# A change to a kernel

A Trainium2 kernel in raw Bass. Each change is traced through the code before it is run; then its result is given, and at the end why.

## The inputs

From the reference program:

~~~python
kernel_name = 'mk_macaron_d2_jaxref_r8_d09a91'
~~~

The reference program's inputs, by name, type and shape:

~~~text
L0_attn_x: float32 [2, 1024, 128]
L0_attn_W_Q: float32 [128, 128]
L0_attn_W_K: float32 [128, 128]
L0_attn_W_V: float32 [128, 128]
L0_attn_W_O: float32 [128, 128]
L0_ffn_Wg: float32 [128, 8]
L0_ffn_W_in: float32 [8, 128, 512]
L0_ffn_W_out: float32 [8, 256, 128]
L1_attn_ln1_g: float32 [128]
L1_attn_ln1_b: float32 [128]
L1_attn_in_W: float32 [128, 256]
L1_attn_in_b: float32 [256]
L1_attn_dw_W: float32 [128, 1, 3]
L1_attn_dw_b: float32 [128]
L1_attn_dt_W: float32 [128, 128]
L1_attn_dt_b: float32 [128]
L1_attn_b_W: float32 [128, 128]
L1_attn_b_b: float32 [128]
L1_attn_c_W: float32 [128, 128]
L1_attn_c_b: float32 [128]
L1_attn_a_log: float32 [128]
L1_attn_d_skip: float32 [128]
L1_attn_out_W: float32 [128, 128]
L1_attn_out_b: float32 [128]
L1_attn_ln2_g: float32 [128]
L1_attn_ln2_b: float32 [128]
L1_attn_f1_W: float32 [128, 256]
L1_attn_f1_b: float32 [256]
L1_attn_f2_W: float32 [256, 128]
L1_attn_f2_b: float32 [128]
L1_ffn_w_ln1: float32 [128]
L1_ffn_Wq: float32 [128, 1024]
L1_ffn_Wkva: float32 [128, 48]
L1_ffn_Wkvb: float32 [16, 512]
L1_ffn_Wo: float32 [1024, 128]
L1_ffn_w_ln2: float32 [128]
L1_ffn_Wgate: float32 [128, 8]
L1_ffn_expert_bias: float32 [8]
L1_ffn_Wg: float32 [8, 128, 64]
L1_ffn_Wu: float32 [8, 128, 64]
L1_ffn_Wd: float32 [8, 64, 128]
L1_ffn_sWg: float32 [1, 128, 64]
L1_ffn_sWu: float32 [1, 128, 64]
L1_ffn_sWd: float32 [1, 64, 128]
~~~

## The kernel

This version passes the check below. Parts that the changes do not touch are left out, as marked.

~~~python
import functools
from contextlib import ExitStack
import numpy as np
import concourse.bass as bass
from concourse import mybir
F32 = mybir.dt.float32
F16 = mybir.dt.float16
BF16 = mybir.dt.bfloat16
ALU = mybir.AluOpType
ACT = mybir.ActivationFunctionType
AX = mybir.AxisListType
P = 128
B, S, D = 2, 1024, 128
# ... lines 14 to 17 left out
H = 16
QUAD = 4
NQ = H // QUAD
NN = B * NQ
KT = S // P
HD0 = D // H
# ... lines 24 to 26 left out
ROPE, NOPE, LAT = 32, 32, 16
# ... lines 28 to 34 left out
def diagonal_steps(base, both):
    return ([((p, base, 0, 512),) for p in range(2)]
            + [((p, base + 1, 0, 384), (p, base + 3, 384, 128)) for p in range(2)]
            + [((0, base + 2, 0, 256), (1, base + 2, 256, 256))])
SCORES = tuple(tuple([((p, kt, 0, 512),) for kt in range(4 * ph) for p in range(2)] + diagonal_steps(4 * ph, ph))
               for ph in range(2))
def unit_steps(ph):
    q = 4 * ph
    return tuple([tuple((p, q + i, q + i, 1, i * P, 0) for i in range(4)) for p in range(2)]
                 + [((p, q + 1, q, 1, 0, 1), (p, q + 3, q, 3, P, 1)) for p in range(2)]
                 + [tuple((p, q + 2, q, 2, 256 * p, 1) for p in range(2))]
                 + [((p, i, 0, 4, 0, 2),) for i in range(4, 4 * ph + 4) if ph for p in range(2)])
UNITS = (unit_steps(0), unit_steps(1))
def group_of_step(ph, i):
    return min(i // 2, len(SCORES[ph]) // 2)
NGRP = tuple(len(x) // 2 + 1 for x in SCORES)
def group_pieces(ph, g):
    return [(kt, off if g < NGRP[ph] - 1 else 0, w) for p, kt, off, w in SCORES[ph][2 * g] if p == 0]
def masked(ph, g):
    return g >= NGRP[ph] - 3
NG = sum(NGRP)
NPR = 4
# ... lines 57 to 63 stand in the diff
            "lath": 1.02, "latl": 1.22, "rot": 7.6, "ffl": 0.6, "ffe": 0.6, "ffm": 1.3}
    LAND = {"crow": 2.2, "send": 2.5, "put": 3.0, "kput": 2.5}
    def __init__(self, latent):
        self.latent = latent
        self.needs, self.streams, self.frees = {}, {}, {}
        self.build()
        self.simulate()
    def add(self, eng, stream, task, *needs):
        self.needs[task] = [x for x in needs if x is not None]
        self.streams.setdefault((eng, stream), []).append(task)
        return task
    def build(self):
        lat, add = self.latent, self.add
        if lat:
            self.prologue_latent()
        else:
            self.prologue_plain()
        for n in range(NN):
            b = n // NQ
            for ph in range(2):
                for i in range(len(UNITS[ph])):
                    u = add("PE", "un", ("un", n, ph, i), ("put", n), ("kput", b) if lat else None)
                    r = add("DVE", "red", ("red", n, ph, i), u)
                    self.frees[u] = [r]
                add("DVE", "m4", ("m4", n, ph), r, ("turn", n - 1, ph) if n else None)
                tn = add("PE", "turn", ("turn", n, ph), ("m4", n, ph))
                self.frees[tn] = [add("DVE", "ct", ("ct", n, ph), tn, ("crow", n - 1, ph) if n else None)]
                add("SP", "crow", ("crow", n, ph), ("ct", n, ph))
                for i in range(len(SCORES[ph])):
                    g = group_of_step(ph, i)
                    old = self.group_before(group(n, ph, g) - NPR)
                    s = add("PE", "sc", ("sc", n, ph, i), ("crow", n, ph))
                    extra = None
                    if lat and n == 0 and ph == 0 and g in (1, 2):
                        extra = ("ffm", 2 * g - 1)
                    x = add("ACT", "exp", ("exp", n, ph, i), s, ("pv",) + old if old else None, extra)
                    self.frees[s] = [x]
                    if i % 2 == 0 and i + 1 < len(SCORES[ph]):
# ... lines 102 to 114 stand in the diff
                self.frees[s] = [add("DVE", "add", ("add", n, ph), s, ("ffm", 3) if lat else None)]
            if not lat:
                add("POOL", "vs", ("vs", n), ("vc", b), ("pv", n - 2, 1, NGRP[1] - 1) if n >= 2 else None)
    def prologue_plain(self):
        add = self.add
        for b in range(B):
            for w in range(2):
                q = add("PE", "pre", ("qk", b, w))
                h = add("ACT", "pre", ("qkh", b, w), q)
                self.frees[q] = [h, add("DVE", "pre", ("qkl", b, w), h)]
            v = add("PE", "pre", ("val", b))
            self.frees[v] = [add("ACT", "pre", ("vc", b), v)]
            add("SP", "put", ("send", b), ("qkl", b, 1))
            for m in range(b * NQ, b * NQ + NQ):
                add("SP", "put", ("put", m), ("send", b), ("put", m - 2) if m >= 2 else None)
    def prologue_latent(self):
        add = self.add
# ... lines 132 to 134 left out
        add("DVE", "pre", ("xql", 0), ("xqh", 0))
        add("DVE", "pre", ("xql", 1), ("xqh", 1))
        add("DVE", "pre", ("wql", 0), ("wqh", 0))
        for b in range(B):
            q = add("PE", "pre", ("key", b))
            m = add("DVE", "pre", ("km", b), q)
            h = add("ACT", "pre", ("kh", b), q)
            lo = add("DVE", "pre", ("kl", b), h)
            self.frees[q] = [m, lo]
            r = add("POOL", "pre", ("krot", b), m)
            add("SP", "kput", ("kput", b), r, lo)
            if not b:
                v = add("PE", "pre", ("val", 0))
                self.frees[v] = [add("ACT", "pre", ("vc", 0), v)]
                for t in (2, 3):
                    add("ACT", "pre", ("xqh", t))
                    add("POOL", "pre", ("xql", t), ("xqh", t))
# ... lines 152 to 155 left out
        for m in range(NN):
            bt = []
            for kind in range(3):
                q = add("PE", "bld", ("bld", m, kind), ("xql", 1 if m < NQ else 3), ("wql", 0))
                if kind < 2:
                    bt.append(add("DVE", "bt", ("bt", m, kind), q, ("rot", m - 1) if m else None))
                    self.frees[q] = [bt[-1]]
                else:
                    h = add("ACT", "lath", ("lath", m), q, ("send", m - 1) if m else None)
                    self.frees[q] = [add("DVE", "latl", ("latl", m), h)]
            add("POOL" if m else "DVE", "rot", ("rot", m), bt[-1], ("send", m - 1) if m else None)
            add("SP", "put", ("send", m), ("rot", m), ("latl", m), ("put", m - 2) if m >= 2 else None)
            add("SP", "put", ("put", m), ("send", m), ("sc", m - 4, 1, len(SCORES[1]) - 1) if m >= 4 else None)
    @staticmethod
    def group_before(g):
# ... lines 171 to 173 left out
        return (n, 0, g) if g < NGRP[0] else (n, 1, g - NGRP[0])
    @staticmethod
    def phase_before(n, ph, kind):
        return (kind, n, 0) if ph else (kind, n - 1, 1) if n else None
    def cost(self, task):
        kind = task[0]
        if kind in ("sc", "exp"):
# ... lines 181 to 186 left out
        if kind == "pv":
            return sum(x[2] for x in group_pieces(*task[2:4])) * 0.0017
        if kind in ("un", "red"):
# ... lines 190 to 195 left out
        if kind == "val" and self.latent:
            return 1.2
        if kind == "vc" and self.latent:
            return 0.4
        if task == ("rot", 0):
            return 3.6
        return self.COST[kind]
    MODE = {"sc": 1, "un": 1, "pv": 2}
    def priority(self, eng, task, t):
        kind = task[0]
        if eng == "PE":
# ... lines 207 to 213 left out
            elif kind == "un":
                if units >= 2 or lead > 4:
                    return None
                v = (1.9 if lead <= 2 else 2.1) + units
            elif kind == "pv":
                g = group(*task[1:])
                e = self.at["exp"]
                ahead = group(e[1], e[2], group_of_step(e[2], e[3])) - g
                v = 2.5 if ahead >= 3 else 3.5
            elif kind == "bld":
                m = task[1] - self.at["un"][1]
                if m > 2:
                    return None
                v = 1.8 if m <= 1 else 3.2
# ... lines 228 to 241 stand in the diff
    def simulate(self):
        engines = ("PE", "ACT", "DVE", "POOL", "SP")
        self.order = {e: [] for e in engines}
        self.pair, self.owner_before = {}, {}
        self.held, self.last_owner = {}, {}
        self.at = {"un": ("un", 0, 0, 0), "sc": ("sc", 0, 0, 0), "exp": ("exp", 0, 0, 0)}
        self.mode = 0
        heads = {s: 0 for s in self.streams}
        free = {e: 0.0 for e in engines}
        seen, self.start = {}, {}
        left = len(self.needs)
        t = 0.0
        while left:
            for s in ("pair0", "pair1", "pair2", "misc"):
                own = self.held.get(s)
                if own and all(seen.get(x, 1e9) + 0.1 <= t for x in self.frees[own]):
                    del self.held[s]
            for e in engines:
                if free[e] > t:
                    continue
                best = None
                for s, h in heads.items():
                    if s[0] != e or h == len(self.streams[s]):
                        continue
                    task = self.streams[s][h]
                    if any(seen.get(x, 1e9) > t for x in self.needs[task]):
# ... lines 268 to 274 stand in the diff
                    v = self.priority(e, task, t)
                    if v is not None and (best is None or v < best[0]):
                        best = (v, s, task, room)
                if best is None:
                    continue
                _, s, task, room = best
                heads[s] += 1
                left -= 1
                c = self.cost(task)
                if e == "PE":
                    m = self.MODE.get(task[0], 3)
                    c += 0.1 * (m != self.mode)
                    self.mode = m
                if room:
                    r = min(room, key=lambda x: seen.get(self.frees[self.last_owner[x]][-1], 0)
                            if x in self.last_owner else -1.0)
                    self.owner_before[task] = self.last_owner.get(r)
                    self.pair[task] = int(r[4:]) if r != "misc" else None
# ... lines 293 to 298 left out
                seen[task] = t + c + self.LAND.get(task[0], 0.2 if e == "PE" else 0.1)
# ... lines 300 to 311 left out
def build_program(nc, a, out):
    with ExitStack() as ctx:
        def sb(name, shape, dt=F32):
            return ctx.enter_context(nc.sbuf_tensor(name, shape, dt))
        def sem(name):
            return ctx.enter_context(nc.semaphore(name))
# ... lines 318 to 322 left out
        PR = sb("PR", [P, NPR, QUAD, TT])
        VS = sb("VS", [P, 2, KT, QUAD, 32])
        OS = sb("OS", [P, S])
        ON = sb("ON", [P, S])
        RX = sb("RX", [P, S])
# ... lines 328 to 349 left out
        wo0 = sb("wo0", [P, NQ, P])
        wo1 = sb("wo1", [P, NQ, P])
        w_lat = sb("w_lat", [P, NQ, P])
        wq0 = sb("wq0", [P, 3, P])
        w_rt0 = sb("w_rt0", [P, E])
        brow = sb("brow", [P, E])
        colp = sb("colp", [P, 20])
        wqn = HLw[0:32, 0:2048].rearrange("p (h m) -> p h m", h=H)
        wkb = HLw[0:32, 2048:2560].rearrange("p (h m) -> p h m", h=H)
        won = [x[0:32, :].rearrange("p (h m) -> p h m", h=H // 2) for x in (OS, ON)]
        mean_w = sb("mean_w", [P, P])
        identf = sb("identf", [P, P])
        idA = sb("idA", [P, 2, P], BF16)
        maskA = sb("maskA", [P, 2, P], BF16)
        maskB = sb("maskB", [P, 2, P], BF16)
# ... lines 365 to 372 stand in the diff
        M4 = sb("M4", [P, 2, 16])
        CT = sb("CT", [16, 2, P], F16)
        rt = PRf[:, 5120:7680].rearrange("p (n c) -> p n c", n=10)
        ohb = sb("ohb", [P, 256], BF16)
        gT = sb("gT", [P, P])
        def pr_part(o, n):
            return PRf[:, o:o + n]
        NSQ = pr_part(0, 2048).rearrange("p (a t) -> p a t", a=NT)
        NRS = pr_part(2048, 4096).rearrange("p (a b t) -> p a b t", a=NT, b=2)
        GB = pr_part(0, 8192).rearrange("p (a e t) -> p a e t", a=2, e=E)
        GE0 = HLw[:, 0:1536].rearrange("p (a t) -> p a t", a=3)
        HF = HLw[:, 1536:4096].rearrange("p (a t) -> p a t", a=NHF)
        XH, XL = (YA[:, :].bitcast(F16)[:, i * T:(i + 1) * T] for i in range(2))
        QSh = QS[:, :, :].rearrange("p h s -> p (h s)")
        WIH, WIL = (QSh[:, i * 4096:(i + 1) * 4096].rearrange("p (e f) -> p e f", e=E) for i in range(2))
# ... lines 388 to 409 left out
        ps = [ctx.enter_context(nc.psum_tensor(f"ps{i}", [P, 2, TT], F32)) for i in range(4)]
        def bank(i):
            return ps[i // 2][:, i % 2, :]
        OUT, MISC = ps[3][:, 0, :], ps[3][:, 1, :]
        gate_d = nc.dram_tensor("gates", (4, E, T), F32, kind="Internal").ap()
        qk_d = nc.dram_tensor("qk", (B, 2, H, 24, S), F16, kind="Internal").ap()
        q_d = nc.dram_tensor("q", (2, 2, QUAD, 64, S), F16, kind="Internal").ap()
# ... lines 417 to 420 left out
        s_const = sem("s_const")
# ... lines 422 to 428 left out
        s_y1 = sem("s_y1")
        s_rpe, s_rdv, s_rac = sem("s_rpe"), sem("s_rdv"), sem("s_rac")
        s_gw = sem("s_gw")
        s_xh, s_xl = sem("s_xh"), sem("s_xl")
        s_wh, s_wlo = sem("s_wh"), sem("s_wlo")
        s_gg = sem("s_gg")
        s_hf = sem("s_hf")
        s_gb = [sem(f"s_gb{g}") for g in range(4)]
        s_ag, s_ge, s_out = sem("s_ag"), sem("s_ge"), sem("s_out")
        s_hg = sem("s_hg")
        s_zero = sem("s_zero")
        s_cdma = sem("s_cdma")
        s_sc = sem("s_sc")
        s_un = sem("s_un")
        s_exp = sem("s_exp")
# ... lines 444 to 450 stand in the diff
        s_proj = sem("s_proj")
        s_add = sem("s_add")
        s_m4 = sem("s_m4")
        s_turn = sem("s_turn")
        s_ct = sem("s_ct")
        s_vs = sem("s_vs")
        s_qk = sem("s_qk")
        s_qkh = sem("s_qkh")
        s_qkl = sem("s_qkl")
        s_val = sem("s_val")
        s_vc = sem("s_vc")
        s_wqh = sem("s_wqh")
        s_wql = sem("s_wql")
        s_xqh = sem("s_xqh")
# ... lines 465 to 470 left out
        s_krot = sem("s_krot")
# ... lines 472 to 504 left out
        def sp_load(sp):
            sp.dma_start(PRf[:, 0:T].rearrange("p (i d) -> p i d", i=NTT),
                         a["x"].rearrange("(i p) d -> p i d", p=P)).then_inc(s_x0, 16)
            loads = [
                (w_rt0[:, :], a["Wg0"]), (wq0[:, :, :], a["Wqkv0"].rearrange("n p m -> p n m")),
                (wo0[:, :, :], a["WoPad0"].rearrange("g p m -> p g m")),
                (brow[:, :], a["expert_bias"].to_broadcast([P, E])), (colp[:, 0:19], a["cols"]), (colw[:, 0:2], a["colw"]),
                (w_inp[:, :, :], a["in_W"].rearrange("p (c m) -> p c m", c=2)),
                (w_dbc[:, 0, :], a["dt_W"]), (w_dbc[:, 1, :], a["b_W"]), (w_dbc[:, 2, :], a["c_W"]),
                (w_outp[:, :], a["out_W"]),
                (w_f1[:, :, :], a["f1_W"].rearrange("p (c m) -> p c m", c=2)),
                (w_f2[:, :, :], a["f2_W"].rearrange("(c p) m -> p c m", p=P)),
            ]
            for dst, src in loads:
                sp.dma_start(dst, src).then_inc(s_w, 16)
            load_moe_weights(sp)
            for dst, src in ((wqn, a["wqn"]), (wkb, a["wkb"]), (won[0], a["won"][:, 0:H // 2]),
                             (won[1], a["won"][:, H // 2:H])):
                sp.dma_start(dst, src).then_inc(s_wc, 16)
        N_WFIRST = 16 * 13
# ... lines 525 to 534 stand in the diff
            ch.up(pool.memset(lessall[:, :], -1.0))
            ch.up(pool.memset(goon[:, :], 1.0))
            ch.wait()
            pool.affine_select(out=identf[:, :], in_=identf[:, :], compare_op=ALU.not_equal, fill=1.0, base=0,
                               pattern=[[-1, P]], channel_multiplier=1).then_inc(s_const, 1)
            for w in range(2):
                rows = slice(64 * w, 64 * w + 64)
                pool.wait_ge(s_const, 3 * w + 1)
                pool.affine_select(out=idA[rows, :, :], in_=idA[rows, :, :], compare_op=ALU.not_equal, fill=1.0,
                                   base=0, pattern=[[64, 2], [-1, P]], channel_multiplier=1).then_inc(s_const, 1)
                pool.affine_select(out=maskA[rows, :, :], in_=maskA[rows, :, :], compare_op=ALU.is_ge, fill=-BIG,
                                   base=0, pattern=[[64, 2], [-1, P]], channel_multiplier=1).then_inc(s_const, 1)
                pool.affine_select(out=maskB[rows, :, :], in_=maskB[rows, :, :], compare_op=ALU.is_ge, fill=-BIG,
                                   base=0, pattern=[[-64, 2], [1, P]], channel_multiplier=-1).then_inc(s_const, 1)
            pool.wait_ge(s_const, 7)
# ... lines 550 to 560 stand in the diff
            for e in range(E):
                ins = pool.memset(desc[:, e:e + 1], float(E - e))
            pool.memset(epsc[:, 0:1], EPS)
            ins = pool.memset(epsc[:, 1:2], EPS * EPS)
            ins.then_inc(s_const, 1)
        def pe_load(pe):
            pe.wait_ge(s_const, N_CONST)
            pe.wait_ge(s_x0, 16)
            for i in range(NTT):
                ins = pe.transpose(bank(i // 4)[:, (i % 4) * P:(i % 4 + 1) * P],
                                   PRf[:, i * P:(i + 1) * P], identf[:, :])
                if i % 4 == 3:
                    ins.then_inc(s_ld, 1)
        def dve_load(dve):
            for t in range(NT):
# ... lines 576 to 613 left out
        def act_norm(act, k, mode, ch):
# ... lines 615 to 621 left out
            for t in range(NT):
                act.wait_ge(s_var, 4 * k + t + 1)
                act.activation(NRS[:, t, w, :], bank(4 + t), ACT.Ln, bias=epsc[:, w:w + 1],
# ... lines 625 to 630 left out
        def act_first_factor(act, ch):
            ch.wait()
            act.preload_act_table_set(LN_EXP)
            for t in range(NT):
                ch.up(act.activation(NRS[:, t, 0, :], NRS[:, t, 0, :], ACT.Ln, bias=epsc[:, 0:1]))
# ... lines 636 to 643 left out
        def pe_router(pe, r, kn, w, cap):
# ... lines 645 to 655 left out
            ins = pe.transpose(bank(3)[:, 0:P], rt[:, 0, 0:P], identf[:, :])
# ... lines 657 to 768 left out
        def moe_schedule(r):
            plan = moe_plan(r)
            per = len(plan)
            each = per // moe_chunks(r)
            rows = []
            for u in range(NT * per):
                t, i = divmod(u, per)
                chunk = i // each + 2
                rows.append((u, t, plan[i], chunk if t == 0 and i % each == 0 and chunk < moe_chunks(r) else None,
# ... lines 778 to 781 left out
        def pool_moe(pool, r):
            base, per = ag_base(r), len(moe_plan(r))
            for u, t, (n, _, gate, _, _), _, _ in moe_schedule(r):
# ... lines 785 to 788 left out
                pool.wait_ge(s_ge, base + u + 1)
                pool.tensor_tensor(GE0[:, u % 3, :], GE0[:, u % 3, :], GB[:, t % 2, gate, :], ALU.mult).then_inc(s_gg, 1)
        def pe_moe(pe, r):
            base, plan = ag_base(r), moe_plan(r)
            per, (xh, xl) = len(plan), moe_parts(r)
# ... lines 794 to 797 left out
            def out_mm(v):
                t, i = divmod(v, per)
                n, _, _, _, down = plan[i]
                pe.wait_ge(s_hf, base + v + 1)
# ... lines 802 to 806 left out
            for u, t, (n, chunk, _, ws, _), _, _ in moe_schedule(r):
# ... lines 808 to 811 left out
                if u >= 3:
                    pe.wait_ge(s_hf, base + u - 2)
# ... lines 814 to 820 left out
        def act_moe(act, r):
            base, plan = ag_base(r), moe_plan(r)
            per, (xh, _) = len(plan), moe_parts(r)
# ... lines 824 to 833 left out
            for u, t, (n, _, _, _, _), chunk, tile in moe_schedule(r):
                act.wait_ge(s_ag, base + u + 1)
                if u >= 3:
                    act.wait_ge(s_hf, base + u - 2)
# ... lines 838 to 843 left out
        def dve_moe(dve, r, ch):
            base, plan = ag_base(r), moe_plan(r)
            per, (xh, xl) = len(plan), moe_parts(r)
# ... lines 847 to 855 left out
            def update(t):
                dve.wait_ge(s_out, base + (t + 1) * per)
# ... lines 858 to 869 left out
            for u, t, (n, _, _, _, _), chunk, tile in moe_schedule(r):
                dve.wait_ge(s_gg, base + u + 1)
                dve.wait_ge(s_ge, base + u + 1)
                if u >= NHF:
                    dve.wait_ge(s_out, base + u - NHF + 1)
# ... lines 875 to 890 left out
        SC0 = float(np.float32(1.0) / np.sqrt(np.float32(HD0)))
# ... lines 892 to 901 left out
        def q_slots(k, n):
            return 2 * n if k == 0 else 4 * (n % 4)
        def hq(ph):
            return slice(ph * TT, (ph + 1) * TT)
        def two(x):
            return x.rearrange("p (h t) -> p h t", t=TT)
        K_A = (PRf[32:64, 6144:7168], OS[32:64, :])
        K_B = (PRf[32:64, 7168:8192], RX[32:64, :])
        def pe_bank_free(pe, c, owner):
            if owner is None:
                return
            kind, args = owner[0], owner[1:]
            if kind == "sc":
                pe.wait_ge(s_exp, c("exp", *args))
            elif kind == "un":
# ... lines 917 to 924 stand in the diff
                pe.wait_ge(s_bt, c("bt", *args))
            elif kind == "bld":
                pe.wait_ge(s_latl, c("latl", args[0]))
            elif kind == "qk":
                pe.wait_ge(s_qkl, c("qkl", *args))
            elif kind == "val":
                pe.wait_ge(s_vc, c("vc", *args))
            else:
                pe.wait_ge(s_km, c("km", *args))
                pe.wait_ge(s_kl, c("kl", *args))
        def pe_unit(pe, k, n, ph, i, pair):
            unit = UNITS[ph][i]
            diag = unit[0][5] == 0
            if diag:
                for half in range(2):
# ... lines 940 to 953 left out
        def pe_scores(pe, k, n, ph, i, pair):
            diag = masked(ph, group_of_step(ph, i))
            for p, kt, off, cols in SCORES[ph][i]:
                sl, b = q_slots(k, n) + p, n // NQ
                terms = [(sl, sl, 1)] if k == 0 else [(b, sl, 1), (2 + b, sl, 0), (b, sl + 2, 0)]
                for j, (ks, qs, crow) in enumerate(terms):
                    for w in range(2):
                        rows = slice(64 * w, 64 * w + CROW + crow)
                        ins = pe.matmul(ps[pair][:, w, off:off + cols], KS[rows, ks, kt * P:(kt + 1) * P],
                                        QS[rows, qs, (ph + 1) * TT - cols:(ph + 1) * TT], start=(j == 0),
                                        stop=(j == len(terms) - 1 and not diag))
                for half in range(2 if diag else 0):
                    for w in range(2):
                        rows = slice(64 * w, 64 * w + 64)
                        ins = pe.matmul(ps[pair][:, w, off:off + P], idA[rows, half, :], maskB[rows, half, :],
                                        start=False, stop=(half == 1))
# ... lines 970 to 976 stand in the diff
                pe.wait_ge(s_wl, N_WL)
            for task in plan.order["PE"]:
                kind, args = task[0], task[1:]
                pair = plan.pair.get(task)
                if task in plan.pair:
                    pe_bank_free(pe, c, plan.owner_before[task])
                if kind == "sc":
                    n, ph, i = args
                    if i == 0:
                        pe.wait_ge(s_crow[ph], crow_value(k, n))
                    pe_scores(pe, k, n, ph, i, pair).then_inc(s_sc, 1)
                elif kind == "un":
                    n, ph, i = args
                    if ph == 0 and i == 0:
                        pe.wait_ge(s_stk[n % 2], stk_value(k, n))
                        if k:
                            pe.wait_ge(s_kdma[n // NQ], 160 * k)
                        elif n == 0:
                            pe.wait_ge(s_zero, ZERO[0])
                            pe.wait_ge(s_cdma, 96)
                    pe_unit(pe, k, n, ph, i, pair).then_inc(s_un, 1)
                elif kind == "pv":
# ... lines 999 to 1007 stand in the diff
                            pe.wait_ge(s_vc, c("vc", 0))
                            pe.wait_ge(s_zero, ZERO[1])
                    buf = group(n, ph, g) % NPR
                    for kt, off, cols in group_pieces(ph, g):
                        for j in range(QUAD):
                            v = VS[:, n % 2, kt, j, :] if k == 0 else V1[:, n // NQ, kt, :]
                            ins = pe.matmul(OUT[32 * j:32 * j + 32, TT - cols:TT], v, PR[:, buf, j, off:off + cols],
                                            start=(g == 0), stop=(g == NGRP[ph] - 1))
                    ins.then_inc(s_pv, 1)
                elif kind == "turn":
# ... lines 1018 to 1027 stand in the diff
                    pe.matmul(MISC, w_o[:, n % NQ, :], ON[:, hq(ph)], start=True, stop=True).then_inc(s_proj, 1)
                elif kind == "qk":
                    b, w = args
                    for h in range(2):
                        ins = pe.matmul(ps[pair][:, h, :], wq0[:, w, :], XN[:, tsl(2 * b + h)], start=True, stop=True)
                    ins.then_inc(s_qk, 1)
                elif kind == "val" and k == 0:
                    b, = args
                    for i in range(KT):
                        ins = pe.matmul(ps[pair][:, i // 4, (i % 4) * P:(i % 4 + 1) * P],
                                        XN[:, (KT * b + i) * P:(KT * b + i + 1) * P], wq0[:, 2, :],
                                        start=True, stop=True)
                    ins.then_inc(s_val, 1)
                elif kind == "val":
                    for i in range(NTT):
                        ins = pe.matmul(ps[pair][:, 0, i * LAT:(i + 1) * LAT], XN[:, i * P:(i + 1) * P],
                                        w_kva[:, 0:LAT], start=True, stop=True)
                    ins.then_inc(s_val, 1)
                elif kind == "key":
# ... lines 1047 to 1050 left out
                else:
                    m, w = args
                    pe.wait_ge(s_wql, k)
                    if m < NQ:
                        pe.wait_ge(s_xqlv, c("xql", 1) - 2 * (k - 1))
# ... lines 1056 to 1064 left out
        def act_attn(act, k, ch):
            plan, c = plan_of(k > 0), counter(k)
# ... lines 1067 to 1071 left out
            for task in plan.order["ACT"]:
                kind, args = task[0], task[1:]
                if kind == "exp":
# ... lines 1075 to 1077 left out
                    pair = plan.pair[("sc", n, ph, i)]
                    act.wait_ge(s_sc, c("sc", n, ph, i))
                    if slot >= NPR:
                        act.wait_ge(s_pv, c("pv", *plan.group_before(slot - NPR)))
                    elif k and slot in (1, 2):
                        act.wait_ge(s_y1, fused + 2 * slot)
                    if i < LASTS[ph]:
                        p = i % 2
                        dst, src = PR[:, slot % NPR, 2 * p:2 * p + 2, :], ps[pair][:, :, :]
                    else:
                        dst = PR[:, slot % NPR, :, 0:256].rearrange("a (p w) t -> a w p t", w=2)
                        src = ps[pair][:, :, :].rearrange("a w (p t) -> a w p t", p=2)
                    act.activation(dst, src, ACT.Exp, scale=0.125 if k else 1.0).then_inc(s_exp, 1)
                elif kind == "ev":
                    n, ph = args
                    act.wait_ge(s_pv, c("pv", n, ph, NGRP[ph] - 1))
                    if n:
                        act.wait_ge(s_on, c("on", n - 1, ph))
                    elif k and ph == 0:
                        act.wait_ge(s_krot, 6 * k)
# ... lines 1098 to 1105 stand in the diff
                    act.activation(RX[:, hq(ph)], RX[:, hq(ph)], ACT.Exp, scale=-1.0).then_inc(s_rx, 1)
                elif kind == "qkh":
                    b, w = args
                    act.wait_ge(s_qk, c("qk", b, w))
                    act.activation(two(HL[:, 2 * w, b * S:(b + 1) * S]), ps[plan.pair[("qk", b, w)]][:, :, :], ACT.Copy,
                                   scale=(SC0, 1.0)[w]).then_inc(s_qkh, 1)
                elif kind == "vc" and k == 0:
                    b, = args
                    act.wait_ge(s_val, c("val", b))
                    act.copy(two(YA[:, b * S:(b + 1) * S]), ps[plan.pair[("val", b)]][:, :, :]).then_inc(s_vc, 1)
                elif kind == "vc":
                    act.wait_ge(s_val, c("val", 0))
                    act.wait_ge(s_zero, ZERO[1])
                    act.copy(V1[:, :, :, 0:LAT], ps[plan.pair[("val", 0)]][:, 0, 0:NTT * LAT]
                             .rearrange("p (b a c) -> p b a c", b=B, c=LAT)).then_inc(s_vc, 1)
# ... lines 1121 to 1127 left out
                elif kind == "kh":
                    b, = args
                    act.wait_ge(s_key, c("key", b))
                    act.copy(two(HL[0:32, b, S:2 * S]), ps[plan.pair[("key", b)]][0:32, :, :]).then_inc(s_kh, 1)
                elif kind == "lath":
# ... lines 1133 to 1136 left out
                    act.activation(two(HL[:, 2, 0:S]), ps[plan.pair[("bld", m, 2)]][:, :, :], ACT.Copy,
                                   scale=1.0 / W_UP).then_inc(s_lath, 1)
                elif kind == "ffl":
                    t, = args
                    act.activation(NRS[:, t, 0, :], NRS[:, t, 0, :], ACT.Ln, bias=epsc[:, 0:1]).then_inc(s_ffl, 1)
# ... lines 1142 to 1145 left out
        def dve_attn(dve, k, ch):
            plan, c = plan_of(k > 0), counter(k)
            if k:
                dve.wait_ge(s_wl, N_WL)
            for task in plan.order["DVE"]:
                kind, args = task[0], task[1:]
                if kind == "red":
                    n, ph, i = args
                    dve.wait_ge(s_un, c("un", n, ph, i))
                    bnk = ps[plan.pair[("un", n, ph, i)]]
# ... lines 1156 to 1163 left out
                    else:
                        for p, qt, _, nk, off, part in unit:
                            ins = dve.tensor_reduce(BM[:, ph, :, p, qt - 4 * ph, part], bnk[:, :, off:off + nk * P],
                                                    AX.X, ALU.max)
                    ins.then_inc(s_red, 1)
                elif kind == "m4":
                    n, ph = args
                    dve.wait_ge(s_red, c("red", n, ph, LASTU[ph]))
                    if n:
                        dve.wait_ge(s_turn, c("turn", n - 1, ph))
                    dve.tensor_reduce(M4[:, ph, :], BM[:, ph, :, :, :, :].rearrange("a w p q i -> a (w p q) i"),
                                      AX.X, ALU.max).then_inc(s_m4, 1)
                elif kind == "ct":
                    n, ph = args
                    dve.wait_ge(s_turn, c("turn", n, ph))
# ... lines 1179 to 1184 stand in the diff
                    if k and n == 0 and ph == 0:
                        dve.wait_ge(s_y1, NT * (FUSED.index(NORM_OF[k]) + 1))
                    x = dest[k][:, tsl(2 * (n // NQ) + ph)]
                    dve.tensor_tensor(x, x, MISC, ALU.add).then_inc(s_add, 1)
                elif kind == "qkl":
                    b, w = args
                    dve.wait_ge(s_qkh, c("qkh", b, w))
                    tok = slice(b * S, (b + 1) * S)
                    dve.scalar_tensor_tensor(out=two(HL[:, 2 * w + 1, tok]), in0=ps[plan.pair[("qk", b, w)]][:, :, :],
                                             scalar=(SC0, 1.0)[w], in1=two(HL[:, 2 * w, tok]), op0=ALU.mult,
                                             op1=ALU.subtract).then_inc(s_qkl, 1)
                elif kind == "xql":
                    t, = args
                    dve.wait_ge(s_xqh, c("xqh", t))
                    dve.tensor_tensor(XQL[:, tsl(t)], XN[:, tsl(t)], XQH[:, tsl(t)], ALU.subtract).then_inc(s_xqlv, 1)
                elif kind == "wql":
# ... lines 1201 to 1207 left out
                elif kind == "km":
                    b, = args
                    dve.wait_ge(s_key, c("key", b))
                    bnk = ps[plan.pair[("key", b)]]
                    dve.tensor_tensor(two(K_A[b]), bnk[32:64, :, :], two(cosT[32:64, :]), ALU.mult)
                    dve.tensor_tensor(two(K_B[b]), bnk[64:96, :, :], two(sinT[64:96, :]), ALU.mult).then_inc(s_km, 1)
                elif kind == "kl":
                    b, = args
                    dve.wait_ge(s_kh, c("kh", b))
                    dve.tensor_tensor(two(HL[0:32, 2 + b, S:2 * S]), ps[plan.pair[("key", b)]][0:32, :, :],
                                      two(HL[0:32, b, S:2 * S]), ALU.subtract).then_inc(s_kl, 1)
                elif kind == "bt":
# ... lines 1220 to 1225 left out
                    dve.scalar_tensor_tensor(out=BT[:, 2 * w:2 * w + 2, :], in0=ps[plan.pair[("bld", m, w)]][:, :, :],
                                             scalar=1.0 / W_UP, in1=two((cosT, sinT)[w]), op0=ALU.mult,
                                             op1=ALU.mult).then_inc(s_bt, 1)
                elif kind == "rot":
                    dve.wait_ge(s_bt, c("bt", 0, 1))
# ... lines 1231 to 1235 left out
                else:
                    m, = args
                    dve.wait_ge(s_lath, c("lath", m))
                    dve.scalar_tensor_tensor(out=two(HL[:, 3, 0:S]), in0=ps[plan.pair[("bld", m, 2)]][:, :, :],
# ... lines 1240 to 1248 left out
        def pool_attn_setup(pool, k):
            if k:
# ... lines 1251 to 1253 left out
                pool.memset(V1[:, :, :, LAT:LAT + 1].rearrange("p b a c -> p (b a) c"), 1.0).then_inc(s_zero, 1)
# ... lines 1255 to 1261 left out
            pool.memset(VS[:, :, :, :, HD0:HD0 + 1].rearrange("p n a j c -> p (n a j) c"), 1.0).then_inc(s_zero, 1)
        def pool_attn(pool, k, ch):
            plan, c = plan_of(k > 0), counter(k)
# ... lines 1265 to 1269 left out
            for place, task in enumerate(plan.order["POOL"]):
                kind, args = task[0], task[1:]
                before = plan.order["POOL"][place - 1] if place else ("start",)
                if before[0] == "krot":
                    pool.wait_ge(s_krot, 6 * (k - 1) + 3 * (before[1] + 1))
                if kind == "on":
                    n, ph = args
                    pool.wait_ge(s_rx, c("rx", n, ph))
                    if n:
                        pool.wait_ge(s_proj, c("proj", n - 1, ph))
                    pool.tensor_tensor(ON[:, hq(ph)], OS[:, hq(ph)], RX[:, hq(ph)], ALU.mult).then_inc(s_on, 1)
                elif kind == "vs":
                    n, = args
                    pool.wait_ge(s_vc, c("vc", n // NQ))
                    if n >= 2:
                        pool.wait_ge(s_pv, c("pv", n - 2, 1, NGRP[1] - 1))
                    src = V0[:, (n // NQ) * KT:(n // NQ + 1) * KT, (n % NQ) * 32:(n % NQ + 1) * 32]
                    pool.tensor_copy(VS[:, n % 2, :, :, 0:HD0],
                                     src.rearrange("p i (j d) -> p i j d", j=QUAD)).then_inc(s_vs, 1)
                elif kind == "xql":
# ... lines 1290 to 1293 left out
                elif kind == "krot":
# ... lines 1295 to 1297 left out
                    pool.wait_ge(s_km, c("km", b))
                    if before[0] == "xql":
# ... lines 1300 to 1302 left out
                    elif before[0] == "rot":
                        pool.wait_ge(s_rot, rot_value(k, before[1]))
                    pool.tensor_tensor(hi, K_A[b], K_B[b], ALU.add).then_inc(s_krot, 1)
                    pool.tensor_tensor(K_A[b], K_A[b], K_B[b], ALU.add).then_inc(s_krot, 1)
                    pool.wait_ge(s_krot, done + 2)
                    pool.tensor_tensor(lo, K_A[b], hi, ALU.subtract).then_inc(s_krot, 1)
                elif kind == "rot":
                    m, = args
                    pool.wait_ge(s_bt, c("bt", m, 1))
# ... lines 1312 to 1327 left out
        def sp_attn(sp, k):
            plan, c = plan_of(k > 0), counter(k)
# ... lines 1330 to 1333 left out
            for task in plan.order["SP"]:
                kind, args = task[0], task[1:]
                if kind == "crow":
                    n, ph = args
                    sp.wait_ge(s_ct, c("ct", n, ph))
                    for w in range(2):
                        for p in range(2):
                            sp.dma_start(QS[64 * w + CROW:64 * w + CROW + 1, q_slots(k, n) + p, hq(ph)],
                                         CT[8 * w + 4 * p:8 * w + 4 * p + 4, ph, :]).then_inc(s_crow[ph], 16)
                elif kind == "send" and k == 0:
                    b, = args
                    sp.wait_ge(s_qkl, c("qkl", b, 1))
# ... lines 1346 to 1359 left out
                elif kind == "send":
# ... lines 1361 to 1365 left out
                    sp.wait_ge(s_latl, c("latl", m))
# ... lines 1367 to 1380 left out
                else:
                    b, = args
                    sp.wait_ge(s_krot, 6 * (k - 1) + 3 * (b + 1))
                    sp.wait_ge(s_kl, c("kl", b))
# ... lines 1385 to 1401 left out
        def pe_comp(pe):
# ... lines 1403 to 1406 left out
            for h in range(H):
                g, j = divmod(h, QUAD)
# ... lines 1409 to 1411 left out
        def act_comp(act):
# ... lines 1413 to 1415 left out
            act.copy(wo1[:, :, :].rearrange("p g m -> p (g m)"), bank(7)).then_inc(s_compd, 1)
# ... lines 1417 to 1443 left out
        def act_scan(act, ch):
# ... lines 1445 to 1465 left out
            for t in range(NT):
                act.activation(DEC[:, tsl(t)], DEC[:, tsl(t)], ACT.Ln, bias=1.0).then_inc(s_sa, 1)
# ... lines 1468 to 1553 left out
        def pe_store(pe):
            pe.wait_ge(s_xup, xup_base["end", 0])
            for i in range(NTT):
                ins = pe.transpose(bank(i // 4)[:, (i % 4) * P:(i % 4 + 1) * P], XT[:, i * P:(i + 1) * P], identf[:, :])
# ... lines 1558 to 1573 left out
        @block.sync
        def _(sp):
            sp_load(sp)
            sp_attn_consts(sp)
            sp_gates(sp, 0, False)
            sp_attn(sp, 0)
            sp.wait_ge(s_xup, 12)
            sp_gates(sp, 1, False)
            sp_last_weights(sp)
            sp_attn(sp, 1)
            sp_gates(sp, 2, True)
            sp_attn(sp, 2)
            sp_gates(sp, 3, True)
            sp_store(sp)
        @block.gpsimd
# ... lines 1589 to 1595 stand in the diff
            pool_moe(pool, 1)
            pool_attn_setup(pool, 1)
            pool_attn(pool, 1, ch)
            pool_moe(pool, 2)
            pool_scan(pool)
            pool_attn(pool, 2, ch)
            pool_moe(pool, 3)
        @block.scalar
        def _(act):
            ch = Chain(act, s_act)
            act.wait_ge(s_const, N_CONST)
            act_norm(act, 0, "plain", ch)
            act_router(act, 0)
            act_comp(act)
            act_moe(act, 0)
# ... lines 1611 to 1660 left out
        def _(dve):
            ch = Chain(dve, s_dve)
            dve_load(dve)
            dve.wait_ge(s_const, N_CONST)
# ... lines 1665 to 1706 left out
def layouts(i):
# ... lines 1708 to 1712 left out
    wo = np.zeros((NQ, QUAD, 32, D), f)
    wo[:, :, 0:HD0, :] = g["L0_attn_W_O"].T.reshape(NQ, QUAD, HD0, D)
# ... lines 1715 to 1730 left out
    d["w_kva"] = np.concatenate([kva[:, :LAT], pad, kva[:, LAT:],
                                 kva[:, LAT:].reshape(D, ROPE // 2, 2)[..., ::-1].reshape(D, ROPE)], axis=1)
    d["wqn"] = wq[:, :, :NOPE].transpose(2, 1, 0)
    kb = np.zeros((NOPE, H, 32), f)
    kb[:, :, :LAT] = g["L1_ffn_Wkvb"].reshape(LAT, H, NOPE).transpose(2, 1, 0)
# ... lines 1736 to 1753 left out
~~~

## The check

Each version is built for the chip and then run in the instruction-level simulator with its race detector on. The run must end, and the outputs must be finite and agree with the reference within bounds. A version can fail by a data race, a semaphore race, a deadlock, NaN or inf, wrong values, a read of memory that it has not written, or a refusal by the build. The simulator fills memory that was never written with NaN and refuses most reads of bytes that still belong to an earlier tile.

## Change 1, to the kernel above

~~~diff
--- before.py
+++ after.py
@@ -57,7 +57,7 @@
 def group(n, ph, g):
     return n * NG + ph * NGRP[0] + g
 class Plan:
-    COST = {"turn": 0.2, "sel": 0.95, "proj": 0.95, "ev": 0.6, "ln": 0.6, "rx": 0.6, "m4": 0.25, "ct": 0.25,
+    COST = {"turn": 0.2, "den": 0.69, "proj": 0.95, "ev": 0.6, "ln": 0.6, "rx": 0.6, "m4": 0.25, "ct": 0.25,
             "add": 0.69, "on": 1.3, "crow": 1.6, "qk": 1.75, "qkh": 1.02, "qkl": 1.22, "val": 1.9,
             "vc": 1.02, "vs": 0.5, "send": 2.4, "put": 1.6, "xqh": 0.6, "xql": 0.69, "wqh": 1.8, "wql": 2.1,
             "key": 1.75, "km": 2.5, "kh": 1.02, "kl": 1.22, "krot": 7.6, "kput": 4.0, "bld": 1.35, "bt": 1.22,
@@ -102,13 +102,14 @@
                         continue
                     need = [x]
                     if g == 0:
-                        need += [self.phase_before(n, ph, "ev"), ("vc", 0) if lat else ("vs", n)]
+                        need += [self.phase_before(n, ph, "ev"), self.phase_before(n, ph, "den"),
+                                 ("vc", 0) if lat else ("vs", n)]
                     add("PE", "pv", ("pv", n, ph, g), *need)
                 last = ("pv", n, ph, NGRP[ph] - 1)
                 add("ACT", "ev", ("ev", n, ph), last, ("on", n - 1, ph) if n else None,
                     ("krot", 1) if lat and n == 0 and ph == 0 else None)
-                s = add("PE", "sel", ("sel", n, ph), ("ev", n, ph))
-                self.frees[s] = [add("ACT", "ln", ("ln", n, ph), s)]
+                s = add("DVE", "den", ("den", n, ph), last, ("on", n - 1, ph) if n else None)
+                add("ACT", "ln", ("ln", n, ph), s)
                 add("ACT", "rx", ("rx", n, ph), ("ln", n, ph))
                 add("POOL", "on", ("on", n, ph), ("rx", n, ph), ("proj", n - 1, ph) if n else None)
                 s = add("PE", "proj", ("proj", n, ph), ("on", n, ph))
@@ -228,14 +229,14 @@
                 if sum(1 for x in self.held.values() if x[0] == "bld") >= (2 if task[1] == 0 else 1):
                     return None
             else:
-                v = {"turn": 0, "qk": 1, "key": 1, "val": 1.9, "sel": 2.6, "proj": 2.7}[kind]
+                v = {"turn": 0, "qk": 1, "key": 1, "val": 1.9, "proj": 2.7}[kind]
                 if task == ("key", 1) and self.at["un"][2] == 0:
                     return None
             if self.mode == self.MODE.get(kind, 3):
                 v -= 0.4
             return v
         order = {"ACT": ("xqh", "qkh", "wqh", "kh", "ev", "lath", "vc", "ln", "exp", "rx", "ffl", "ffe"),
-                 "DVE": ("ct", "m4", "xql", "qkl", "wql", "bt", "rot", "km", "latl", "kl", "add", "red"),
+                 "DVE": ("ct", "m4", "den", "xql", "qkl", "wql", "bt", "rot", "km", "latl", "kl", "add", "red"),
                  "POOL": ("vs", "krot", "xql", "rot", "on", "ffm"),
                  "SP": ("crow", "kput", "send", "put")}[eng]
         return order.index(kind)
@@ -268,7 +269,7 @@
                         continue
                     room = None
                     if task in self.frees:
-                        kinds = ("misc",) if task[0] in ("turn", "sel", "proj") else ("pair0", "pair1", "pair2")
+                        kinds = ("misc",) if task[0] in ("turn", "proj") else ("pair0", "pair1", "pair2")
                         room = [x for x in kinds if x not in self.held]
                         if not room:
                             continue
@@ -365,8 +366,6 @@
         lessall = sb("lessall", [P, P], BF16)
         goon = sb("goon", [P, 256])
         onesb = sb("onesb", [P, P], BF16)
-        sel0 = sb("sel0", [P, P])
-        sel1 = sb("sel1", [P, P])
         desc = sb("desc", [P, E])
         epsc = sb("epsc", [P, 5])
         BM = sb("BM", [P, 2, 2, 2, 4, 3])
@@ -444,7 +443,7 @@
         s_red = sem("s_red")
         s_pv = sem("s_pv")
         s_ev = sem("s_ev")
-        s_sel = sem("s_sel")
+        s_den = sem("s_den")
         s_ln = sem("s_ln")
         s_rx = sem("s_rx")
         s_on = sem("s_on")
@@ -525,10 +524,10 @@
         def load_moe_weights(sp):
             sp.dma_start(w_in, a["W_in"].rearrange("e p f -> p e f")).then_inc(s_wm, 16)
             sp.dma_start(w_out, a["W_out"].rearrange("e (c p) o -> p e c o", p=P)).then_inc(s_wm, 16)
-        N_CONST = 15
+        N_CONST = 13
         def pool_const(pool):
             ch = Chain(pool, s_pool)
-            for m in (identf, sel0, sel1):
+            for m in (identf,):
                 ch.up(pool.memset(m[:, :], 0.0))
             for m in (idA, maskA, maskB):
                 ch.up(pool.memset(m[:, :, :], 0.0))
@@ -550,11 +549,6 @@
             pool.affine_select(out=lessall[:, :], in_=lessall[:, :], compare_op=ALU.is_ge, fill=0.0, base=0,
                                pattern=[[-1, P]], channel_multiplier=1).then_inc(s_const, 1)
             pool.memset(goon[:, :].rearrange("p (e b) -> p e b", e=E)[:, :, 0:1], 0.0).then_inc(s_const, 1)
-            for m, r in ((sel0, HD0), (sel1, LAT)):
-                pool.affine_select(out=m[:, :].rearrange("p (j c) -> p j c", j=QUAD),
-                                   in_=m[:, :].rearrange("p (j c) -> p j c", j=QUAD),
-                                   compare_op=ALU.not_equal, fill=1.0, base=-r,
-                                   pattern=[[-32, QUAD], [0, 32]], channel_multiplier=1).then_inc(s_const, 1)
             pool.memset(onesb[:, :], 1.0).then_inc(s_const, 1)
             pool.memset(mean_w[:, :], 1.0 / D).then_inc(s_const, 1)
             pool.memset(BM[:, :, :, :, :, :].rearrange("p a b c d e -> p (a b c d e)"), -3e38).then_inc(s_const, 1)
@@ -917,8 +911,6 @@
                 pe.wait_ge(s_red, c("red", *args))
             elif kind == "turn":
                 pe.wait_ge(s_ct, c("ct", *args))
-            elif kind == "sel":
-                pe.wait_ge(s_ln, c("ln", *args))
             elif kind == "proj":
                 pe.wait_ge(s_add, c("add", *args))
             elif kind == "bld" and args[1] < 2:
@@ -970,7 +962,7 @@
             return ins
         def pe_attn(pe, k, kn):
             plan, c = plan_of(k > 0), counter(k)
-            w_o, sel_w = (wo1, sel1) if k else (wo0, sel0)
+            w_o = wo1 if k else wo0
             pe.wait_ge(s_xn, 4 * (kn + 1))
             pe.wait_ge(s_w, N_WFIRST)
             if k:
@@ -999,9 +991,9 @@
                     n, ph, g = args
                     pe.wait_ge(s_exp, c("exp", n, ph, min(2 * g + 1, LASTS[ph])))
                     if g == 0:
-                        old = plan.phase_before(n, ph, "ev")
-                        if old:
-                            pe.wait_ge(s_ev, c(*old))
+                        if n or ph:
+                            pe.wait_ge(s_ev, c(*plan.phase_before(n, ph, "ev")))
+                            pe.wait_ge(s_den, c(*plan.phase_before(n, ph, "den")))
                         if k == 0:
                             pe.wait_ge(s_vs, c("vs", n))
                         else:
@@ -1018,10 +1010,6 @@
                     n, ph = args
                     pe.wait_ge(s_m4, c("m4", n, ph))
                     pe.transpose(MISC[0:16, 0:P], M4[:, ph, :], identf[:, :]).then_inc(s_turn, 1)
-                elif kind == "sel":
-                    n, ph = args
-                    pe.wait_ge(s_ev, c("ev", n, ph))
-                    pe.matmul(MISC, sel_w[:, :], OS[:, hq(ph)], start=True, stop=True).then_inc(s_sel, 1)
                 elif kind == "proj":
                     n, ph = args
                     pe.wait_ge(s_on, c("on", n, ph))
@@ -1098,8 +1086,8 @@
                     act.copy(OS[:, hq(ph)], OUT).then_inc(s_ev, 1)
                 elif kind == "ln":
                     n, ph = args
-                    act.wait_ge(s_sel, c("sel", n, ph))
-                    act.activation(RX[:, hq(ph)], MISC, ACT.Ln).then_inc(s_ln, 1)
+                    act.wait_ge(s_den, c("den", n, ph))
+                    act.activation(RX[:, hq(ph)], RX[:, hq(ph)], ACT.Ln).then_inc(s_ln, 1)
                 elif kind == "rx":
                     n, ph = args
                     act.wait_ge(s_ln, c("ln", n, ph))
@@ -1179,6 +1167,14 @@
                     if n or k:
                         dve.wait_ge(s_crow[ph], crow_value(k, n - 1))
                     dve.tensor_copy(CT[:, ph, :], MISC[0:16, 0:P]).then_inc(s_ct, 1)
+                elif kind == "den":
+                    n, ph = args
+                    dve.wait_ge(s_pv, c("pv", n, ph, NGRP[ph] - 1))
+                    if n:
+                        dve.wait_ge(s_on, c("on", n - 1, ph))
+                    elif k and ph == 0:
+                        dve.wait_ge(s_krot, 6 * k)
+                    dve.stream_shuffle(RX[:, hq(ph)], OUT, [LAT if k else HD0] * 32).then_inc(s_den, 1)
                 elif kind == "add":
                     n, ph = args
                     dve.wait_ge(s_proj, c("proj", n, ph))
@@ -1589,7 +1585,7 @@
         def _(pool):
             pool_const(pool)
             ch = Chain(pool, s_pool)
-            ch.n = 8
+            ch.n = 6
             pool_attn_setup(pool, 0)
             pool_moe(pool, 0)
             pool_attn(pool, 0, ch)
~~~

### Trace

1. The diff, in order.
   - `COST`: "sel" 0.95 leaves, "den" 0.69 enters.
   - `build`: pv with g == 0 needs the previous ev and the previous den. den is a DVE task needing the last pv and `("on", n - 1, ph)`. ln now needs den.
   - Priorities: "sel" leaves PE; "den" is third on DVE. The `misc` kinds lose sel.
   - Buffers sel0 and sel1 go, s_sel becomes s_den, N_CONST goes 15 to 13, and pool_const loses two memsets and two affine_selects.
   - PE: the sel owner branch and the sel matmul into MISC go; pv waits on s_ev and s_den.
   - ACT: ln reads RX in place instead of MISC. DVE: a new stream_shuffle from OUT (bank 6) to RX. Pool: `ch.n = 6`.

2. Constants. The s_const increments are identf 1, then three for each of two w (7), lessall 8, goon 9, onesb 10, mean_w 11, BM 12, and the last epsc 13. That equals `N_CONST = 13`. The waits `3 * w + 1` give 1 and 4, and the wait for 7 precedes the removed code. The chain counts identf, three masks, lessall and goon, which makes 6 and equals `ch.n = 6`. Both counts agree.

3. Is the shuffle the same function as the matmul? The old selector was 1 at row 32j + r for every column of block j, with r = HD0 = 128/16 = 8 or LAT = 16. A mask `[8] * 32` or `[16] * 32` gives each lane of a 32-row group that group's lane r. The ones columns are written at `HD0:HD0 + 1` in VS and `LAT:LAT + 1` in V1, so row r holds the sum of exponentials. PV fills 4 x 32 = 128 rows and 512 columns. The shuffle has one PSUM input, fp32, and an SBUF output; VectorE may read PSUM. The values match.

4. RX hazards. den(n, ph) overwrites `RX[:, hq(ph)]`, last read by on(n-1, ph). The line `dve.wait_ge(s_on, c("on", n - 1, ph))` closes that. ln waits s_den, and rx waits s_ln. For k > 0, `K_B[1]` lives in `RX[32:64, :]`, and the first den waits `s_krot, 6 * k`; two krot tasks give three increments each, so 6 per layer. den(0, 1) follows on the same queue.

5. OUT reuse. For n = 0, ph = 1 the first pv waits ev(0,0) and den(0,0); in the middle, n = 3, ph = 0 waits (2,1); at the end, n = 7, ph = 1 waits (7,0). Both readers are covered before PE writes OUT again.

6. Can the two readers of OUT meet? ev is `act.copy(OS[:, hq(ph)], OUT)` after `s_pv`; den is the shuffle of OUT after the same `s_pv` value. Neither waits for the other. The Trainium skill's PSUM page says ScalarE and VectorE on one bank and quadrant collide, read against read included, with wrong data for the readers. OUT is one bank, and both span all four quadrants. The nearest shown pair, km and kh, reads rows 32:96 against 0:32, so it does not share a quadrant. qkl waits qkh, and kl waits kh. This is an unordered bank conflict on every (n, ph) unless queues happen to separate them. Whether the simulator reports two reads is not stated on the page.

7. What orders on's read of OS? on reads `OS[:, hq(ph)]` and `RX[:, hq(ph)]` and waits only `s_rx` and an older proj. Before, rx came after ln, sel and ev, so s_rx implied ev. Now the chain is rx, ln, den, last pv; ev is not on it. Only ACT's queue position can order ev before rx. The PSUM page says the ScalarE queue is strict FIFO, and the kernel itself signals pairs such as km by the last increment, so ev ahead of rx would suffice.

8. Is ev always ahead of ln in the ACT order? For most (n, ph), ev's needs are last pv and on(n-1); den has the same needs and ln follows den by 0.69 or more. ev ranks above ln, so ev goes first. The exception is the latent plan at n = 0, ph = 0: ev also needs `("krot", 1)`, and den's needs list does not have it.

9. Trace that case. `("key", 1)` is refused while `self.at["un"][2] == 0`, so key 1 starts only after un(0,1,0). From there: key 1.75, km 2.5, krot 7.6, about 12 without queueing, and Pool may already hold a rot of 7.6. The other chain from the last unit of phase 0: a red, m4 0.25, turn 0.2, ct 0.25, crow 1.6 + 2.2, five scores and exps, then pv; roughly 12 as well. The two ends are close, and exact unit and exp costs are left out.

10. If krot 1 ends later than den by about 1.5, the plan places ln(0,0), then rx(0,0), before ev(0,0) on ACT. Phase 1 exps rank above rx, but thirteen units must come before crow(0,1), so ACT has little else to do. At run time den waits for krot, ln and rx follow, and s_rx releases on(0,0) on Pool while ev is still writing OS. on would then read OS unordered with its writer. That is a race on this placement; the left-out costs decide whether it occurs.

11. Could the unplanned krot wait in den deadlock instead? DVE stops at den(0,0) until krot 1, which needs km 1 on DVE. If den were placed before km 1, the wait would never end. key 1 is released at the first unit of phase 1 and km ranks above red, while den must wait for crow, scores and three pv groups. km 1 should come first by several microseconds. Pool tasks ahead of krot 1 were started after their DVE producers, so they add no cycle while km 1 is early. Unlikely.

12. Removed waits. sel's PE wait on ev went with the block, which is what step 7 concerns. The MISC owners left are turn and proj, with s_ct and s_add. The counter's code is left out; den is issued in (n, ph) order, so a count per kind fits.

13. Weighing. The arithmetic, counts and RX reuse hold. Two orderings were lost together with sel: ACT and DVE now read bank 6 with nothing between them, and on no longer depends on ev except through ACT's queue, which the latent plan may reverse at (0,0). Both lead to the same class. A hang through den's krot wait ranks below. The forecast is an access conflict, with a pass quite possible if simultaneous reads are tolerated and krot 1 ends in time.

Verdict before the run: it fails with a data race (chance of passing: 46 in 100).

### Result

The version failed with a data race.

~~~text
PsumBankConflict: PSUM bank conflict (core 0): Activation READ(ps3) and the earlier DVE READ(ps3) both use PSUM bank 6, partitions 0-31, and nothing orders them: the earlier instruction is DVE instruction #158 and engine Activation is only synchronized with DVE instructions through #153.
Prior Instruction I-16307 : DVE StreamShuffle wait:S[s_pv]>=3 out=[dt.float32@RX_set:[[1024, 128], [1, 512]]] in=[dt.float32@ps3_set:[[1024, 128], [1, 512]]] mask=(8, 8, 8, 8, 8, 8, 8, 8, 8, 8, 8, 8, 8, 8, 8, 8, 8, 8, 8, 8, 8, 8, 8, 8, 8, 8, 8, 8, 8, 8, 8, 8)  update:S[s_den]++1
Current Instruction I-1970 : ACT TensorCopy wait:S[s_pv]>=3 out=[dt.float32@OS_set:[[1024, 128], [1, 512]]] in=[dt.float32@ps3_set:[[1024, 128], [1, 512]]]  update:S[s_ev]++1
~~~

## Trying a fix

Step 6 found this fault: DVE #158, the StreamShuffle `den(0, 0)` of layer 0, and `ev`'s TensorCopy both wait `s_pv` >= 3 and read bank 6, while Activation knows DVE only through #153. `den` must wait for `ev`, which also closes step 7's lost order.

~~~diff
--- before.py
+++ after.py
@@ -109,5 +109,5 @@
                 add("ACT", "ev", ("ev", n, ph), last, ("on", n - 1, ph) if n else None,
                     ("krot", 1) if lat and n == 0 and ph == 0 else None)
-                s = add("DVE", "den", ("den", n, ph), last, ("on", n - 1, ph) if n else None)
+                add("DVE", "den", ("den", n, ph), ("ev", n, ph), ("on", n - 1, ph) if n else None)
                 add("ACT", "ln", ("ln", n, ph), s)
                 add("ACT", "rx", ("rx", n, ph), ("ln", n, ph))
@@ -1171,4 +1171,5 @@
                     n, ph = args
                     dve.wait_ge(s_pv, c("pv", n, ph, NGRP[ph] - 1))
+                    dve.wait_ge(s_ev, c("ev", n, ph))
                     if n:
                         dve.wait_ge(s_on, c("on", n - 1, ph))
~~~

Both readers of bank 6 now run one after the other in every phase, and `on` follows `ev` through `rx`, `ln` and `den`. The plan carries the same edge, so `den` is placed after `krot` 1 and the hang of step 11 goes too. `s_ev` rises only on ACT's queue, so its counts stay sound. What remains is a reordered plan meeting a left-out wait, or an RX user in left-out lines. A pass is likely. Chance of passing: 88 in 100.

The patched version deadlocked.

~~~text
DeadlockException: Deadlock detected!
simulate(): machine quiescent with 38 timeline(s) still parked — deadlock:
  core 0 I-1066: parked on SemWait { wait: SyncWait { sync_type: semaphore, id: 146, ant_name: Some("s_rx"), wait_mode: sem_ge_imm, wait_value: Some(1), wait_reg: None }, receive_overhead_ns: 35 }
  core 0 I-1068: parked on DeviceAcquire { device: Engine { engine: Pool, component: WAIT_STAGE }, role: OTHER, parts: DeviceParts { mask: 65535, mode: 0 } }
  core 0 I-16307: parked on SemWait { wait: SyncWait { sync_type: semaphore, id: 139, ant_name: Some("s_un"), wait_mode: sem_ge_imm, wait_value: Some(22), wait_reg: None }, receive_overhead_ns: 7 }
  core 0 I-16308: parked on DeviceAcquire { device: Engine { engine: DVE, component: WAIT_STAGE }, role: OTHER, parts: DeviceParts { mask: 65535, mode: 0 } }
[cut]
~~~

### A second try, on top of the first

The bank conflict is no longer reported; the first patch brought or uncovered a stall. `Pool` waits `s_rx` >= 1, which is `on(0, 0)` of layer 0. The wait `s_un` >= 22 on DVE is `red(1, 0, 3)`: 5 + 13 units of n = 0, then 4. I-16307, the shuffle in the first run, is now that wait, so the edge from `ev` likely moved `den(0, 0)` behind it. The message is cut before PE and Activation, and no printed wait closes the cycle; a left-out one likely does. A repair must order the readers while `den` keeps the place at which it already ran. So `ev` now waits for `den`, `ln` waits for `ev` to keep `on` behind the OS write, and `den` gets its missing `krot` edge in the plan.

~~~diff
--- before.py
+++ after.py
@@ -107,8 +107,8 @@
                     add("PE", "pv", ("pv", n, ph, g), *need)
                 last = ("pv", n, ph, NGRP[ph] - 1)
-                add("ACT", "ev", ("ev", n, ph), last, ("on", n - 1, ph) if n else None,
+                add("DVE", "den", ("den", n, ph), last, ("on", n - 1, ph) if n else None,
                     ("krot", 1) if lat and n == 0 and ph == 0 else None)
-                add("DVE", "den", ("den", n, ph), ("ev", n, ph), ("on", n - 1, ph) if n else None)
-                add("ACT", "ln", ("ln", n, ph), s)
+                add("ACT", "ev", ("ev", n, ph), ("den", n, ph))
+                add("ACT", "ln", ("ln", n, ph), ("ev", n, ph))
                 add("ACT", "rx", ("rx", n, ph), ("ln", n, ph))
                 add("POOL", "on", ("on", n, ph), ("rx", n, ph), ("proj", n - 1, ph) if n else None)
@@ -1084,7 +1084,9 @@
                     elif k and ph == 0:
                         act.wait_ge(s_krot, 6 * k)
+                    act.wait_ge(s_den, c("den", n, ph))
                     act.copy(OS[:, hq(ph)], OUT).then_inc(s_ev, 1)
                 elif kind == "ln":
                     n, ph = args
+                    act.wait_ge(s_ev, c("ev", n, ph))
                     act.wait_ge(s_den, c("den", n, ph))
                     act.activation(RX[:, hq(ph)], RX[:, hq(ph)], ACT.Ln).then_inc(s_ln, 1)
@@ -1171,5 +1173,4 @@
                     n, ph = args
                     dve.wait_ge(s_pv, c("pv", n, ph, NGRP[ph] - 1))
-                    dve.wait_ge(s_ev, c("ev", n, ph))
                     if n:
                         dve.wait_ge(s_on, c("on", n - 1, ph))
~~~

The first patch left `ln` needing `s`, which after its edit named the last score task, not `den`, so the plan could put `ln` ahead of `ev` on ACT: a cycle, since `den` waited for `ev`. Here `ln` needs `ev`, and `ev` needs `den`, in the plan and at run time alike. Bank 6 is read in turn, and `on` follows both. Left-out waits and RX users remain the risk; a pass is likely. Chance of passing: 86 in 100.

The patched version passed the check.

The code now gives the order `den`, `ev`, `ln`, and the simulator accepts it; the patched version was not run on a chip. It cures the bank conflict and the stall. `pv`'s wait for `s_den` is now redundant. The second cause guessed at left-out lines. Its "no printed wait closes the cycle" is false, as its own forecast shows: the first patch dropped `s =`. Its "A repair must order the readers while `den` keeps the place at which it already ran" is too strict: `den` after `ev` orders the readers as well, provided that `ln` needs `den` in the plan; no run tests that version. No run tests the `krot` edge alone.

## Why change 1 failed

The rule that decides the first fault stands on the Trainium skill's PSUM page: two engines may not use one bank and quadrant unordered, even when both only read. Before the change `ev` was the only printed reader of `OUT`, and the matmul `sel` stood between `ev` and `ln`.

The deadlock came from the first patch. With `s =` gone, `add("ACT", "ln", ("ln", n, ph), s)` took the last score task as its need. The plan could then put `ln` ahead of `ev` on ACT, while at run time `ln` waits for `den` and `den` for `ev`. Exps queued behind `ln` also hold the pairs that PE needs for its units. The printed message is cut before ACT and PE, so this cycle is read from the code. The rule: the queue orders and the run-time waits together must form no cycle. A plan that has an edge, direct or through other tasks, for each run-time wait ensures this; a missing edge leaves it to the placement.

A chip would likely be harmed by the first fault: one pv count releases both reads, and the page measured error 1004 and wrong data for overlapping ScalarE and VectorE reads.

The trace in hindsight. Step 6 decided it. The result settles its open doubt: the simulator does report two reads.

Step 13 is false in "Two orderings were lost together with sel". One was lost, the path from `ev` to `on`. The bank 6 pair is new.

Steps 8 to 10 name a second fault, `on` reading OS before `ev`, and rest partly on left-out costs; no run shows it. The patched version does not have it: `ln` waits for `s_ev`, so `s_rx` implies `ev` again. Step 11's doubt about the unplanned krot wait in `den` also goes, since the plan now gives `den` the need `("krot", 1)`. The counts in steps 2, 5, 9 and 10 hold.

To carry over. When a change gives a PSUM bank a second reader or writer on another engine, check that one access waits for the other, directly or through a chain of waits, or that they use different quadrants; a shared wait on the producing matmul does not order them, and two reads of one bank and quadrant count as a conflict. When a repair edits a planned task, check that each later use of its variable still names that task.
